# A change to a kernel

A Trainium2 kernel in Tile. Each change is traced through the code before it is run; then its result is given, and at the end why.

## The inputs

From the reference program:

~~~python
kernel_name = 'mk_adj_resnorm_d2_adj_512_050c91'
_drawn_inputs = setup_inputs
def setup_inputs(seed: int = 0):
    np.random.seed(seed)
    _w = jnp.asarray
    def _rec_inputs():
        import jax
        import jax.numpy as jnp
        _gk = jax.random.key(seed)
        x = -0.0002928 + 1 * jax.random.normal(jax.random.fold_in(_gk, 1), (3327, 512), jnp.float32)
        _a = jax.random.bernoulli(jax.random.fold_in(_gk, 2), 0.00961827, (3327, 3327))
        _af = _a.astype(jnp.float32)
        adj = _af
        return x, adj
    x, adj = _rec_inputs()
    def _L0_gnn_setup():
        import jax, jax.numpy as jnp
        import numpy as np
        N = 8192
        D = 512
        L = 2
        NEG_SLOPE = 0.01
        def _gat_layer(x, W, adj):
            proj = x @ W
            Wh, Ws = jnp.split(proj, 2, axis=-1)
            scores = Wh @ Ws.T
            a = jax.nn.softmax(scores, axis=-1) * adj
            out = a @ Wh
            out = out + x
            return jax.nn.leaky_relu(out, NEG_SLOPE)
        key = jax.random.key(seed)
        k1, k2, k3 = jax.random.split(key, 3)
        inputs = jax.random.normal(k1, (N, D), dtype=jnp.float32)
        adj = jax.random.randint(k2, (N, N), 0, 2).astype(jnp.float32)
        W_stack = jax.random.normal(k3, (L, D, 2 * D), dtype=jnp.float32) * (1.0 / np.sqrt(D))
        return {'inputs': inputs, 'adj': adj, 'W_stack': W_stack}
    _L0_gnn_all = _L0_gnn_setup()
    _L0_gnn_in = {k: v for k, v in _L0_gnn_all.items() if k in ('W_stack', )}
    del _L0_gnn_all
    def _L1_gnn_setup():
        import jax, jax.numpy as jnp
        import numpy as np
        def _bin_sign(v):
            return jnp.sign(v)
        def _bin_sign_z(v):
            return jnp.maximum(jnp.sign(v), 0.0)
        key = jax.random.key(seed)
        k1, k2, k3 = jax.random.split(key, 3)
        N, D_IN, D_OUT = (8192, 512, 512)
        x = jax.random.normal(k1, (N, D_IN), dtype=jnp.float32)
        support = jax.random.uniform(k2, (N, N), dtype=jnp.float32)
        weight = jax.random.normal(k3, (D_OUT, D_IN), dtype=jnp.float32)
        return {'x': x, 'support': support, 'weight': weight}
    _L1_gnn_all = _L1_gnn_setup()
    _L1_gnn_in = {k: v for k, v in _L1_gnn_all.items() if k in ('weight', )}
    del _L1_gnn_all
    return {
        "x": x,
        "adj": adj,
        "L0_gnn_W_stack": _L0_gnn_in["W_stack"],
        "L1_gnn_weight": _L1_gnn_in["weight"],
    }
def setup_inputs(seed=0):
    import zlib
    import numpy as np
    out = dict(_drawn_inputs(seed))
    spreads = {}
    factors = {}
    for name, (base, spread) in spreads.items():
        noise = np.random.default_rng([zlib.crc32(name.encode()), seed]).standard_normal(out[name].shape)
        drawn = base * np.exp(spread * noise) if base else spread * noise
        out[name] = jnp.asarray(drawn.astype(out[name].dtype))
    for name, factor in factors.items():
        out[name] = (out[name] * factor).astype(out[name].dtype)
    return out
~~~

## The kernel

This version passes the check below. Parts that the changes do not touch are left out, as marked.

~~~python
from contextlib import ExitStack
import concourse.bass as bass
import concourse.tile as tile
from concourse import mybir
from concourse.bass import ts
from concourse.masks import make_identity
from concourse._compat import with_exitstack
F32 = mybir.dt.float32
F16 = mybir.dt.float16
F8 = mybir.dt.float8e4
BF16 = mybir.dt.bfloat16
I32 = mybir.dt.int32
AF = mybir.ActivationFunctionType
ALU = mybir.AluOpType
AX = mybir.AxisListType
PSUM = bass.MemoryType.PSUM
P = 128
CT = 4
CW = CT * P
B = 32
HW = CW // 2
NEG_SLOPE = 0.01
EPS = 1e-5
FAR = -1e30
FIELD = 1024.0
WHOLE = 12582912.0
B11, T1, T2, B22, T3, B21, T4 = range(7)
QUADS = ((1, 2, 3, 4), ())
ORDER = (11, 3, 8, 23, 16, 14, 12, 9, 22, 1, 20, 25, 4,
# ... lines 30 to 32 left out
EXTRA = (3, 23, 22, 9, 20, 21, 13, 7, 5, 2)
# ... lines 34 to 47 left out
):
    nc = tc.nc
    N, D = x.shape
    L = w_stack.shape[0]
    KD = D // P
    HD = D // 2
    NT = -(-N // P)
    NC = -(-NT // CT)
    NQ = NT // 2
    assert NT % 2 == 0 and D == 4 * P
    def rows(t):
        return min(P, N - t * P)
    def tiles_of(c):
        return range(c * CT, min(NT, (c + 1) * CT))
    def halves_of(c):
        return [g for g in (2 * c, 2 * c + 1) if g < NQ]
    def dense(c):
        return 0 < c and len(halves_of(c)) == 2 and c < NC
    def half_tiles(g):
        return (2 * g, 2 * g + 1)
    def half_cols(g):
        return g * HW, min(HW, N - g * HW)
    keep = ctx.enter_context(tc.tile_pool(name="keep", bufs=1))
    ring = ctx.enter_context(tc.tile_pool(name="ring", bufs=2))
    ops = ctx.enter_context(tc.tile_pool(name="ops", bufs=2))
    small = ctx.enter_context(tc.tile_pool(name="small", bufs=4))
    ps_ch = ctx.enter_context(tc.tile_pool(name="ps_ch", bufs=3, space=PSUM))
    ps_acc = ctx.enter_context(tc.tile_pool(name="ps_acc", bufs=4, space=PSUM))
# ... lines 76 to 78 left out
    def slot(shape, dtype, name):
        return ring.tile(shape, dtype, tag="s", bufs=SBUFS, name=name)
# ... lines 81 to 104 left out
    pad = P - rows(NT - 1)
    there = keep.tile([P, 2], F32, name="there")
    nc.vector.reduce_sum(there[:, 0:1], ident[:, : P - pad], axis=AX.X)
    nc.vector.tensor_scalar(there[:, 1:2], there[:, 0:1], -1.0, -FAR, ALU.add, ALU.mult)
    wh = [keep.tile([P, 3, HD], F32, name=f"wh{q}") for q in range(NQ)]
    x1_d = tc.dram_tile([N, D], F32, name="x1_d")
    h_d = tc.dram_tile([N, D], F32, name="h_d")
    pk_d = tc.dram_tile([P, NT, HD], F16, name="pk_d")
    adj_d = tc.dram_tile([NQ, P, NQ, 2, HW], F8, name="adj_d")
    xs_d = [tc.dram_tile([NQ, P, 7, 2, P], F32, name=f"xs_d{l}") for l in range(L)]
    xq_d = [tc.dram_tile([NQ // 2, 2, P, 13, P], F32, name=f"xq_d{l}") for l in range(L)]
# ... lines 116 to 125 stand in the diff
        cut = r - r % 16
        engines = eng if isinstance(eng, tuple) else (eng,)
        if cut:
            engines[0].dma_start(out=dst[:cut], in_=src[:cut])
        if cut < r:
            engines[-1].dma_start(out=dst[cut:r], in_=src[cut:r])
    def load_laid(eng, dst, src, n):
        full = n // B
        cut = (n - full * B) // 16 * 16
        for a in range(P // B):
            if full:
                eng.dma_start(
                    out=dst[ts(a, B), :full],
                    in_=src[: full * B, ts(a, P)].rearrange("(r v) f -> v r f", v=B),
                )
            for lo, hi in ((0, cut), (cut, n - full * B)):
                if lo < hi:
                    eng.dma_start(
                        out=dst[a * B + lo : a * B + hi, full],
                        in_=src[full * B + lo : full * B + hi, ts(a, P)],
# ... lines 146 to 148 left out
    def copy_out(n, dst, src):
        if n % 2:
            nc.scalar.copy(dst, src)
# ... lines 152 to 154 left out
    def seven(lane, name, multiply, c11, c12, c21, c22):
        pool, tag = lane
        bank, held = {}, {}
# ... lines 158 to 161 left out
        def copied(i, b):
            if not held:
                two = slot([P, 2, HW], F32, f"h_{name}")
                held.update(zip(("p5", "u2"), (two[:, 0], two[:, 1])))
            nc.scalar.copy(held[i], bank[b])
        def add(to, a, b):
            nc.vector.tensor_tensor(to, a, b, ALU.add)
        def seeded():
            bank["X"] = pool.tile([P, HW], F32, tag=tag, name=f"pX_{name}")
# ... lines 171 to 182 left out
    def sums_by(eng, *of):
        return [
            lambda to=to, a=a, b=b, op=op: eng.tensor_tensor(to, a, b, op) for to, a, b, op in of
        ]
    def left_sums(a11, a12, a21, a22, s1, s2, s3, s4, eng=nc.vector):
# ... lines 188 to 198 left out
        for w, _ in todo:
# ... lines 200 to 206 left out
        for do in todo:
            do()
    def weave(*lists):
        at = [
            ((i + 0.5) / len(part), n, do) if callable(do) else (do[0], n, do[1])
            for n, part in enumerate(lists) for i, do in enumerate(part)
        ]
        for _, _, do in sorted(at, key=lambda e: e[:2]):
# ... lines 215 to 223 left out
    def key_sums(l, q, a, xT):
# ... lines 225 to 227 left out
        of = {
# ... lines 229 to 233 left out
    def quad_sums(l, i, pair0, pair1):
        of = (pair0, pair1)
# ... lines 236 to 238 left out
        held = [slot([P, 4, P], F32, f"xh{e}_{l}_{i}") for e in range(2)]
        at = {n: held[n // 4][:, n % 4] for n in range(6)}
# ... lines 241 to 244 left out
        def sub(to, a, b, eng=nc.gpsimd):
            eng.tensor_tensor(to, a, b, ALU.subtract)
        def add(to, a, b, eng=nc.gpsimd):
            eng.tensor_tensor(to, a, b, ALU.add)
        def whole(e, n, src):
            nc.scalar.copy(staged[e][:, n : n + 2], src)
        def one(e, n, src):
            nc.scalar.copy(staged[e][:, n], src)
        def first():
            sub(at["x3"], x_(A22, 1, 0), x_(A22, 0, 0))
            sub(at["x22"], x_(S1, 0, 1), at["x3"])
            sub(at["x5"], x_(A12, 1, 1), x_(A12, 0, 1))
            add(at["x9"], x_(S1, 0, 1), at["x5"])
        def second():
            add(at["x25"], x_(A22, 1, 0), at["x22"])
            add(at["x1"], x_(A12, 1, 1), x_(A21, 1, 1))
            sub(at[0], x_(S3, 0, 0), x_(S4, 0, 0))
            add(at["x13"], at["x9"], at[0])
        def third():
            sub(at["x6"], x_(S4, 0, 1), at[0])
            sub(at[1], x_(A11, 0, 1), x_(A11, 1, 1))
            sub(at["x20"], at["x9"], at[1])
            sub(at["x7"], at[1], at["x13"])
        def fourth():
            sub(at["x18"], x_(S4, 1, 0), at["x7"])
            add(at[2], x_(S1, 0, 0), at["x9"])
            add(at["x19"], x_(S3, 0, 0), at[2])
            sub(at[3], x_(S3, 0, 0), at["x9"])
        def fifth():
            add(at["x23"], x_(A21, 0, 1), at[3])
            sub(at["x12"], at["x23"], x_(A21, 1, 1))
            sub(at["x11"], x_(A11, 1, 0), at["x23"])
            sub(at[4], at[3], x_(S1, 1, 0))
        def sixth():
            add(at["x16"], x_(S1, 0, 0), at[4])
            one(0, 10, x_(S2, 1, 0))
            whole(0, 11, of[1][S3])
            nc.gpsimd.dma_start(out=xq_d[l][i, 0], in_=staged[0][:, :13])
        def seventh():
            sub(at[5], x_(S3, 1, 1), at["x22"])
            sub(at["x17"], at[5], x_(S4, 1, 1))
            whole(1, 7, of[1][A12])
            whole(1, 9, of[1][S1])
            one(1, 11, x_(A21, 0, 1))
# ... lines 289 to 315 stand in the diff
            nc.sync.dma_start(out=w_rows[l, h, k], in_=w_rows_of(l, h, k))
    def transpose_w(l, h, k, lane):
        pool, tag = lane
        pt = pool.tile([P, D], F32, tag=tag, name=f"pwT_{l}_{h}_{k}")
        for d in range(KD):
            nc.tensor.transpose(pt[:, ts(d, P)], w_rows[l, h, d][:, ts(k, P)], ident)
        wT[l, h, k] = slot([P, D], F32, f"wTs_{l}_{h}_{k}")
        nc.scalar.copy(wT[l, h, k], pt)
    def load_w_laid(l, h, t):
        wt = w_laid[l, h, t] = slot([P, KD, P], F32, f"wl{h}_{l}_{t}")
        for a in range(P // B):
            nc.sync.dma_start(
                out=wt[ts(a, B)],
# ... lines 329 to 332 left out
    def turn_w(l, h, t):
        if t == 0:
            for k in range(KD):
                wT[l, h, k] = slot([P, D], F32, f"wTs_{l}_{h}_{k}")
        wt = w_laid.pop((l, h, t))
        for k in range(KD):
            nc.vector.transpose(
                wT[l, h, k].rearrange("p (r c) -> p r c", c=P)[:, :, ts(t, B)],
                wt[:, :, ts(k, B)],
            )
    def sums_w(l):
        wsum_of[l] = ops.tile([P, 4, 2, HD], F32, tag="gb", bufs=1, name=f"wsum_{l}")
        def part(k, half):
            lo, hi = w_rows[l, 0, k], w_rows[l, 0, 2 + k]
            b11, b12, b21, b22 = lo[:, :HD], lo[:, HD:], hi[:, :HD], hi[:, HD:]
            t1, t2, t3, t4 = (wsum_of[l][:, i, k] for i in range(4))
            for to, x1, x2 in ((t1, b12, b11), (t2, b22, t1)) if half == 0 else (
                (t3, b22, b12), (t4, b21, t2)
            ):
                nc.vector.tensor_tensor(to, x1, x2, ALU.subtract)
        return [lambda k=k, half=half: part(k, half) for half in range(2) for k in range(2)]
# ... lines 354 to 365 left out
    def project(l, pre):
# ... lines 367 to 417 left out
        lo, hi = wa[:, 0:2], wa[:, 2:4]
# ... lines 419 to 424 left out
        def left(lo, hi):
            of = {A11: lo[:, :, :HD], A12: hi[:, :, :HD], A21: lo[:, :, HD:], A22: hi[:, :, HD:]}
# ... lines 427 to 429 left out
        def keys(c, a, of):
# ... lines 431 to 434 left out
            def store():
                to = xs_d[l][q]
                eng = nc.sync if q // 2 in QUADS[l] else nc.gpsimd
                for raw in (A11, A12, A22):
                    eng.dma_start(out=to[:, raw], in_=of[raw])
                eng.dma_start(out=to[:, S1 : S2 + 1], in_=of["s12"])
                eng.dma_start(out=to[:, S4 : S3 + 1], in_=of["s34"])
            return todo + [store]
        def project_values(c, a, lane):
            q = c * CT // 2 + a
            of = {}
            b12 = slot([P, HD], F32, f"wb12_{l}_{q}")
# ... lines 447 to 453 left out
            t12 = slot([P, 2, HD], F32, f"t12_{l}_{q}")
            t34 = slot([P, 2, HD], F32, f"t34_{l}_{q}")
            done = right_sums(b11, b12, b21, b22, t12[:, 0], t12[:, 1], t34[:, 0], t34[:, 1])
            for n, (t, e) in enumerate(((t12, 0), (t34, 2))):
                done.insert(
# ... lines 459 to 461 left out
            of_pair[q] = of
            return (
                keys(c, a, of), seven(lane, f"wh_{l}_{q}", multiply, b11, b12, b21, b22), done
            )
        def queries(c, lanes):
            xT = xTs[c]
            if len(halves_of(c)) == 1:
                two = [slot([P, 2, 2, P], F32, f"gt{e}_{l}_{c}") for e in range(2)]
                lo, hi = (slot([P, 2, HW], F32, f"gsp_{l}_{c}_{e}") for e in range(2))
                gs = {B11: lo[:, :, :P], B21: hi[:, :, :P], B22: hi[:, :, P:]}
                gs.update(zip((T1, T2, T3, T4), (t[:, e] for t in two for e in range(2))))
            else:
                gs = {i: slot([P, 2, HW], F32, f"gsp_{l}_{c}_{i}") for i in range(7)}
            def store(*which):
                for i in which:
                    nc.gpsimd.dma_start(out=gs_d[l][c][:, i], in_=gs[i])
            if len(halves_of(c)) == 1:
                def one(e):
                    pg = ps_ch.tile([P, HW], F32, tag="ch", name=f"pg_{l}_{c}_{e}")
                    for k in range(KD):
                        nc.tensor.matmul(
                            pg, m[:, k, ts(e, P)], xT[:, k, :HW],
                            start=(k == 0), stop=(k == KD - 1),
                        )
                    copy_out(e, (lo if e < 2 else hi)[:, e % 2], pg)
                last_sums = right_sums(
                    gs[B11], lo[:, :, P:], *(gs[i] for i in (B21, B22, T1, T2, T3, T4))
# ... lines 489 to 495 stand in the diff
            xr = {B11: lo[:, :, :HW], B21: hi[:, :, :HW], B22: hi[:, :, HW:]}
            for i in (T1, T2, T3, T4):
                xr[i] = slot([P, 2, HW], F32, f"xt_{l}_{c}_{i}")
            sums = right_sums(
                xr[B11], lo[:, :, HW:], *(xr[i] for i in (B21, B22, T1, T2, T3, T4))
            )
            def multiply(et):
# ... lines 503 to 506 left out
                            start=(start and k == 0), stop=(k == 1), skip_group_check=True,
                        )
                return go
            done = [lambda: store(B11, B21, B22)] + right_sums(
                gs[B11], b12, *(gs[i] for i in (B21, B22, T1, T2, T3, T4))
            ) + [lambda: store(T1, T2, T3, T4)]
            one, two = (
                seven(lanes[et], f"g_{l}_{c}_{et}", multiply(et), gs[B11][:, et],
# ... lines 515 to 521 stand in the diff
            run(left_sums(
                *(of[i] for i in (A11, A12, A21, A22, S1, S2, S3, S4)),
                eng=nc.gpsimd if l else nc.vector,
            ))
            if l > 0:
                for e in range(2):
                    nc.scalar.copy(m[:, 2 * e : 2 * e + 2], m_of[l][e])
        chains, pairs_of, of_pair, more_of, rest = {}, {}, {}, {}, []
# ... lines 530 to 532 left out
        if l == 0:
# ... lines 534 to 540 left out
            for do in first + second[:4]:
                do()
                turns.pop(0)()
# ... lines 544 to 546 left out
        else:
            parts = [project_values(0, a, lane) for a, lane in enumerate((ch_lane, acc_lane))]
# ... lines 549 to 553 left out
        for c in range(NC):
            turns = heavy(0.5, rest)
            rest = more_of.pop(c, [])
            if c + 1 < NC:
# ... lines 558 to 572 left out
            else:
                one, two = chains[c]
                pairs = pairs_of[c]
                quad, sums = [], []
                if c in QUADS[l]:
                    quad = quad_sums(l, c, of_pair[2 * c], of_pair[2 * c + 1])
                if len(pairs) == 2:
                    sums = [(0.53 + 0.09 * n, do) for n, do in enumerate(pairs[0][2])]
                rest = pairs[-1][2] + rest
                weave(one + two, sum((part[1] for part in pairs), []), turns, quad, sums)
        run(rest)
    bw = []
    def binary_weight(k, wt):
# ... lines 586 to 588 left out
        nc.vector.scalar_tensor_tensor(sg, wt, 0.0, neg, ALU.is_gt, ALU.subtract)
        bw.append(sg)
    def attention(l, att):
        last = l == L - 1
        steps = [(g, q) for g in range(NQ) for q in range(NQ)]
        ahead = [(c, q, s) for c in range(NC) for q in range(NQ) for s in range(2)]
        sc, top, total, off, adj, acc, gs, xs, ch = ({} for _ in range(9))
        asum, ws, out_, early = {}, {}, {}, {}
        WS = 3
        quads = QUADS[l]
        beside[l] = ps_tr.tile([P, 2, HW], F32, tag="tr", name=f"beside_{l}")
        ga = ops.tile([P, 7, 2, HW], F32, tag="ga", bufs=1, name=f"ga_{l}")
        gb = ops.tile([P, 5, 2, HW], F32, tag="gb", bufs=1, name=f"gb_{l}")
        def query(c, i):
            if c % 2 and i < 5:
                return gb[:, i, :, : len(halves_of(c)) * P]
            return ga[:, i, :, : len(halves_of(c)) * P]
        def query_extra(c, j):
            return (ga if c % 2 else gb)[:, j, :, : len(halves_of(c)) * P]
# ... lines 608 to 615 stand in the diff
            if dense(c) and i in quads:
                nc.sync.dma_start(out=t[:, :13], in_=xq_d[l][i, e])
                xs.update({(c, i, f"x{r}"): t[:, n] for n, r in enumerate(STAGED[e])})
                return
            t = t.rearrange("p (i k) f -> p i k f", k=2)
            nc.sync.dma_start(out=t[:, :4], in_=xs_d[l][q][:, :4])
            nc.sync.dma_start(out=t[:, 4:], in_=xs_d[l][q][:, 4:])
            xs.update({(c, q, a): t[:, a] for a in range(7)})
        def product(c, q, bank, a, b, start):
            if start:
                w = len(halves_of(c)) * P
                ch[bank] = ps_ch.tile([P, w], F32, tag="ch", name=f"p{bank}_{l}_{c}_{q}")
            for k in range(2):
                nc.tensor.matmul(
                    ch[bank], xs[c, q, a][:, k], query(c, b)[:, k],
                    start=(start and k == 0), stop=(k == 1), skip_group_check=True,
                )
        def quad_scores(c, i):
            mine = halves_of(c)
            w = len(mine) * P
            for q in (2 * i, 2 * i + 1):
                for g in mine:
                    sc[g, q] = slot([P, 2, HW], F32, f"s_{l}_{g}_{q}")
            lo, hi = mine[0], mine[-1]
            at = {}
            for e in range(4):
                q = 2 * i + e // 2
                at[f"c{e}0"] = sc[lo, q][:, e % 2, :w]
                at[f"c{e}1"] = sc[hi, q][:, e % 2, HW - w :]
            bank = {}
            def fresh(n):
                at[n] = att.tile([P, w], F32, tag=n, bufs=1, name=f"q{n}_{l}_{c}_{i}")
                return at[n]
            begins = {11: "P", 8: "Q", 3: "R", 24: "S", 10: "T", 17: "V"}
            joins = dict(zip(
                (23, 12, 1, 4, 7, 6, 18, 14, 22, 25, 21, 19, 5, 2, 16, 9, 20, 13, 15, 0),
                "PPPPPPPQQQQQQQRRRRST",
            ))
            def one(r):
                b = begins.get(r) or joins[r]
                if r in begins:
                    bank[b] = ps_ch.tile([P, w], F32, tag="ch", name=f"p{b}_{l}_{c}_{i}")
                if r in QUERY:
# ... lines 659 to 666 stand in the diff
                )
            def keep_as(b, name):
                nc.scalar.copy(at[name] if name[0] == "c" else fresh(name), bank[b])
            def seed(b, name):
                nc.scalar.copy(bank[b], at[name])
            def out(name, b, other):
                nc.vector.tensor_tensor(at[name], bank[b], at[other], ALU.add)
            def more(name):
                nc.vector.tensor_tensor(at[name], at[name], at["u3"], ALU.add)
            place = {r: (n + 0.5) / 6.5 for n, r in enumerate(ORDER)}
            got = [(at_, lambda r=r: one(r)) for r, at_ in place.items()]
            for r, b, name in (
                (11, "P", "c10"), (8, "Q", "c21"), (23, "P", "c11"), (14, "Q", "c31"),
                (22, "Q", "u2"), (1, "P", "c30"), (25, "Q", "u3"), (20, "R", "c01"),
                (4, "P", "c20"), (13, "R", "c00"),
            ):
                got.append((place[r] + 0.03, lambda b=b, name=name: keep_as(b, name)))
            for r, b, name, other in (
                (16, "R", "c10", "c10"), (12, "P", "c31", "c31"), (9, "R", "c11", "c11"),
                (21, "Q", "c10", "c10"), (7, "P", "c00", "c00"), (24, "S", "u3", "u3"),
                (6, "P", "c01", "c01"), (5, "Q", "c01", "c01"), (15, "S", "c20", "c20"),
                (18, "P", "c21", "c21"), (2, "Q", "c11", "c11"), (10, "T", "c21", "c21"),
                (17, "V", "c30", "c30"), (0, "T", "c31", "c31"),
            ):
                got.append((
                    place[r] + 0.082, lambda name=name, b=b, other=other: out(name, b, other)
# ... lines 693 to 704 stand in the diff
                early.setdefault(v + k, []).append((at_ - k, do))
        def maximum(i, q):
            t = sc[i, q]
            if q == NQ - 1 and pad:
                nc.vector.tensor_scalar(
                    t[:, 1], t[:, 1], there[:, 0:1], there[:, 1:2], ALU.mult, ALU.add
                )
            if q == 1:
                top[i] = att.tile([P, 2, HW], F32, tag=f"top{i % 2}", bufs=1,
# ... lines 714 to 717 left out
        def scores(c, q, s):
            if dense(c) and q // 2 in quads:
# ... lines 720 to 722 left out
            mine = halves_of(c)
            if s == 0:
                for i in mine:
                    sc[i, q] = slot([P, 2, HW], F32, f"s_{l}_{i}_{q}")
            w = len(mine) * P
            lo, hi = sc[mine[0], q][:, :, :w], sc[mine[-1], q][:, :, HW - w :]
            c11, c21, c12, c22 = lo[:, 0], lo[:, 1], hi[:, 0], hi[:, 1]
            def copied(name, bank):
                ch[name] = att.tile([P, w], F32, tag=name, bufs=1, name=f"{name}_{l}_{c}_{q}")
                nc.scalar.copy(ch[name], ch[bank])
            def z1():
                product(c, q, "Z", A11, B11, True)
                ch["X"] = ps_ch.tile([P, w], F32, tag="ch", name=f"pX_{l}_{c}_{q}")
                nc.scalar.copy(ch["X"], ch["Z"])
            def y5():
                product(c, q, "Y", S1, T1, True)
# ... lines 739 to 742 left out
            def y3():
                product(c, q, "Y", S4, B22, False)
            def add12():
                nc.vector.tensor_tensor(c12, ch["Y"], ch["u2"], ALU.add)
            def z7():
                product(c, q, "Z", S3, T3, False)
            def add22():
                nc.vector.tensor_tensor(c22, ch["Z"], ch["p5"], ALU.add)
            def x2():
                product(c, q, "X", A12, B21, False)
                nc.scalar.copy(c11, ch["X"])
            def z4():
                product(c, q, "Z", A22, T4, False)
                nc.scalar.copy(c21, ch["Z"])
# ... lines 757 to 772 stand in the diff
            return [
                (0.02, z7), (0.15, add22), (0.35, x2), (0.68, z4),
            ] + [(0.62, lambda i=i: maximum(i, q)) for i in mine[1:]]
        def column_max(g):
            w = HW // B
            part = small.tile([P, w], F32, tag="mxq", bufs=1, name=f"mxq_{l}_{g}")
# ... lines 779 to 812 stand in the diff
            adj[g, q] = at
            def some(j, m, w=HW):
                k = j * N + i0
                if k + m * N <= N * N:
                    return adjT.rearrange("j i -> (j i)")[k : k + m * N].rearrange(
                        "(j i) -> j i", i=N
                    )[:, :w]
                return adjT[j : j + m, i0 : i0 + w]
            j1, j2 = 2 * q * P, (2 * q + 1) * P
            r = rows(2 * q + 1)
# ... lines 823 to 835 left out
        def spread(g):
            nc.scalar.copy(beside[l][:, 0], off[g])
        def shift(g, q):
            s = sc[g, q]
            at = beside[l][:, 0:1]
            nc.vector.tensor_tensor(s, s, at.to_broadcast([P, 2, HW]), ALU.subtract)
        def exponential(g, q):
            if q == 0:
                total[g] = att.tile([P, 2, HW], F32, tag="total", name=f"total_{l}_{g}")
                nc.scalar.activation(total[g], sc[g, q], AF.Exp)
            nc.scalar.activation(sc[g, q], sc[g, q], AF.Exp)
        def running(g, q):
            if q > 0:
                nc.vector.tensor_tensor(total[g], total[g], sc[g, q], ALU.add)
        def masked(g, q):
            s = sc[g, q]
            nc.vector.tensor_tensor(s, s, adj[g, q], ALU.mult)
            sums(g, q, s)
# ... lines 854 to 863 left out
        def exact(g, q):
            at = adj.pop((g, q))
            i = g * NQ + q
            at = at.rearrange("p a i -> p (a i)")
            nc.vector.scalar_tensor_tensor(
                dull, at, 0.0, at, ALU.is_gt, ALU.not_equal, accum_out=cnt[:, i : i + 1],
                saturate=False,
            )
        def sums(g, q, s):
            t = att.tile([P, 3, P], F32, tag="as", bufs=3, name=f"as_{l}_{g}_{q}")
            a11, a21, a12, a22 = s[:, 0, :P], s[:, 0, P:], s[:, 1, :P], s[:, 1, P:]
            s2, s3, s4 = (t[:, i] for i in range(3))
# ... lines 876 to 881 left out
            t = att.tile([P, 4, HD], F32, tag="ws", bufs=WS, name=f"ws_{l}_{g}_{q}")
# ... lines 883 to 892 left out
                    ps_acc.tile([P, 2, HD], F32, tag="acc", name=f"acc_{l}_{g}_{i}")
# ... lines 894 to 907 left out
        def take_out(g, i):
# ... lines 909 to 916 left out
            lo, hi = (out_.get(g) or (None, None))
            if i == 1:
                nc.scalar.copy(s("p1"), acc[g][0][:, 0])
                nc.vector.tensor_tensor(lo[:, :HD], acc[g][0][:, 1], out_["p1"], ALU.add)
            elif i == 3:
                nc.vector.tensor_tensor(s("u2"), acc[g][1][:, 0], out_["p1"], ALU.add)
                nc.vector.tensor_tensor(s("u3"), acc[g][1][:, 1], out_["u2"], ALU.add)
            elif i == 5:
                c12 = lo[:, HD:]
                nc.vector.tensor_tensor(c12, acc[g][2][:, 0], out_["u2"], ALU.add)
                nc.vector.tensor_tensor(hi[:, HD:], acc[g][2][:, 0], out_["u3"], ALU.add)
                nc.vector.tensor_tensor(c12, acc[g][2][:, 1], c12, ALU.add)
            elif i == 6:
                nc.vector.tensor_tensor(hi[:, :HD], acc[g][3][:, 0], out_["u3"], ALU.add)
        def finish(g):
            sm = total[g][:, 0]
            nc.gpsimd.tensor_tensor(sm, sm, total[g][:, 1], ALU.add)
            pz = beside[l][:, 1].rearrange("p (i r) -> p i r", i=2)
            rz = small.tile([P, 2], F32, tag="rz", name=f"rz_{l}_{g}")
            hs = out_.pop(g)
            mine = half_tiles(g)
            held = {}
            def norm():
                for i in range(2):
                    nc.tensor.transpose(pz[:, i], sm[:, ts(i, P)], ident)
                nc.vector.reduce_sum(rz, pz, axis=AX.X)
                nc.vector.reciprocal(rz, rz)
            def fetch(i):
                t = mine[i]
                span = slice(t * P, t * P + rows(t))
                for name, src in (("xres", x1_d), ("x0", x)) if last else (("xres", x),):
# ... lines 948 to 960 stand in the diff
                if last:
                    nc.vector.tensor_tensor(hh[:r], hh[:r], held[i, "x0"][:r], ALU.add)
                load_rows(nc.gpsimd, h_d[span, :] if last else x1_d[span, :], hh, r)
            def sign(i):
                t, hh = mine[i], hs[i]
                r = rows(t)
                st = small.tile([P, 6], F32, tag="bn", name=f"bn_{t}")
                nc.vector.bn_stats(st[:r], hh[:r])
                nc.vector.bn_aggr(mv[:r, t, :], st[:r])
                top_ = att.tile([P, HD], F16, tag="op1", bufs=1, name=f"ba_{t}")
                nc.vector.tensor_scalar(
                    top_[:r], hh[:r, HD:], mv[:r, t, 0:1], FIELD, ALU.is_gt, ALU.mult
                )
                if g < SOON:
                    to = att.tile([P, HD], F16, tag="ou2", bufs=1, name=f"pk_{t}")
                else:
                    to = packed(t)
                nc.vector.scalar_tensor_tensor(
                    to[:r], hh[:r, :HD], mv[:r, t, 0:1], top_[:r], ALU.is_gt, ALU.add
                )
                if g < SOON:
                    nc.gpsimd.dma_start(out=pk_d[:, t], in_=to)
# ... lines 983 to 990 stand in the diff
            ] if g < NQ - 1 else [
                norm, lambda: residual(0), lambda: (sign(0), fetch(1)),
                lambda: residual(1), lambda: sign(1),
            ]
        if last:
            wts = {}
            def load_weight(k):
                wts[k] = ring.tile([P, D], F32, tag="h", name=f"wT_{k}")
                nc.sync.dma_start(out=wts[k], in_=weightT[ts(k, P), :])
            for k in range(KD):
                early[4 * k - 24] = [(0.9, lambda k=k: load_weight(k))]
                early[4 * k - 22] = [(0.7, lambda k=k: binary_weight(k, wts.pop(k)))]
            for n, do in enumerate(checks):
                early.setdefault(NQ * SOON + 2 + n, []).append((0.66, do))
            n0, n1 = len(ahead) - LOOK + 1, len(steps)
            some = part(0, 0, SOON) + part(0, SOON, EARLY)
            for n, e in enumerate(some):
                at = n * (n1 - n0) / len(some)
                early.setdefault(n0 + int(at), []).append(
                    (0.15 + 0.75 * (at - int(at)), lambda e=e: aggregate(*e))
                )
            early.setdefault(n1 - 2, []).append((0.9, lambda: constants(0, NT - 2)))
            for n in range(3):
                early.setdefault(n1 - 4 + n, []).append((0.95, lambda n=n: load_h(n)))
        else:
            end = len(ahead) - LOOK
            parts = []
            for i in range(2 * KD):
                h, t = divmod(i, KD)
                early[end - 22 + 2 * i] = [(0.9, lambda h=h, t=t: load_w_laid(l + 1, h, t))]
                early.setdefault(end - 6 + i, []).append(
# ... lines 1022 to 1044 left out
            def keys_of_first(a):
                of, todo = key_sums(l + 1, a, a, x_first[l + 1])
                run(todo)
                keys_first[l + 1, a] = of, []
            laid, n = [], len(steps)
            for a in range(CT):
                early.setdefault(n - 9 + a, []).append((0.9, lambda a=a: load_first(a)))
                early.setdefault(n - 4 + a // 2, []).append((0.45, lambda a=a: turn_first(a)))
            for a in range(CT // 2):
                early.setdefault(n - 2, []).append((0.6 + a / 10, lambda a=a: keys_of_first(a)))
            for i in range(4):
                early.setdefault(end + 7 + i, []).append((0.65, lambda: parts.pop(0)()))
        first = NQ * (NQ - 3) - 4
        mine = [i for i, e in enumerate(steps) if e[1] % L == l]
        late = [i for i in mine if i >= first][::-1]
        alone = list(range(11 - LOOK, -2, 2))
        room = [i for i, e in enumerate(steps[:first]) if e[1] % L != l and 3 <= e[1] < 10]
# ... lines 1062 to 1064 left out
        blocks = {i: steps[i] for i in mine if i < first}
        blocks.update({i: steps[j] for i, j in zip(places, late)})
        later, after = [], []
        for v in range(-LOOK - 4, len(steps)):
            u = v + LOOK
            if 0 <= v + WS - 1 < len(steps):
                load_ws(*steps[v + WS - 1])
            if 0 <= v + 4 < len(steps):
                load_adj(*steps[v + 4])
            if v + 4 in blocks and (v + 4 < 0 or blocks[v + 4] != steps[v + 4]):
                load_adj(*blocks[v + 4])
            if 0 <= u + 2 < len(ahead):
                c, q, h = ahead[u + 2]
                if h == 0:
                    load_xs(c, q)
            if u == -4:
                load_gs(0, 0, 7)
# ... lines 1082 to 1089 stand in the diff
                    (at, lambda c=c, n=n: load_gs(c + 1, n)) for n, at in ((5, 0.43), (6, 0.8))
# ... lines 1091 to 1111 stand in the diff
                work += values(*steps[v])
            work += early.get(v, [])
            for _, do in sorted(work, key=lambda e: e[0]):
                do()
            if v >= 0 and steps[v][1] == NQ - 1:
                later += finish(steps[v][0])
            if last:
                load_products(v)
        if not last:
            for do in later:
                do()
            return
        some = part(1, 0, EARLY) + part(2, 0, EARLY)
        for n, do in enumerate(later):
            do()
            for e in some[20 * n : 20 * n + 20]:
                aggregate(*e)
        finale(att)
# ... lines 1130 to 1133 left out
    pk, ah, po, whole = {}, {}, {}, {}
    def packed(t):
        return pk[t // 4][:, t % 4]
    def load_products(v):
        n = v - NQ * SOON - NQ
        if n == -1:
            for j in (5, 6):
                pk[j] = slot([P, 4, HD], F16, f"pk_{j}")
            if rows(NT - 1) < P:
                nc.gpsimd.memset(packed(NT - 1), 0.0)
        if 0 <= n < SOON:
            if n % 2 == 0:
                pk[n // 2] = pk.get(n // 2) or slot([P, 4, HD], F16, f"pk_{n // 2}")
# ... lines 1147 to 1156 left out
    def part(g, lo, hi):
# ... lines 1158 to 1166 left out
    def aggregate(g, p, a, e):
        if (p, a, e) == (0, 0, 0):
# ... lines 1169 to 1171 left out
            else:
                whole[g] = pool.tile([P, 2, HW], F32, tag=tag, name=f"agg_{g}")
# ... lines 1174 to 1200 left out
    def checks_of():
# ... lines 1202 to 1217 left out
        def across():
# ... lines 1219 to 1226 left out
    def finale(att):
        near = late["near"]
        def cut(g, e=None):
# ... lines 1230 to 1233 left out
            to, of = (c, whole[g]) if e is None else (c[:, e], po[g][e])
            nc.scalar.activation(to, of, AF.Identity, scale=1.0 / FIELD, bias=near)
        def part_two(g, e=None):
            r, c = r_of[g]
            at = slice(None) if e is None else e
            of = whole[g] if e is None else po[g][e]
# ... lines 1240 to 1248 left out
                pw[t] = ps_acc.tile([P, D], F32, tag="acc", name=f"pxw_{t}")
# ... lines 1250 to 1271 left out
        def scaled(t, *engines, by_act=False):
            r = rows(t)
            h = h_of[t][:r]
            m2, rs = out_of[t]
            nc.vector.reciprocal(rs[:r], rs[:r])
            if by_act:
                nm = small.tile([P, 1], F32, tag="nm", name=f"nm_{t}")
                nc.vector.scalar_tensor_tensor(
                    nm[:r], m2[:r, 0:1], -1.0, rs[:r], ALU.mult, ALU.mult
                )
                nc.scalar.activation(h, h, AF.Identity, scale=rs[:r], bias=nm[:r])
            else:
                nc.vector.tensor_scalar(h, h, m2[:r, 0:1], rs[:r], ALU.subtract, ALU.mult)
            load_rows(engines, out[t * P : t * P + r, :], h, r)
# ... lines 1286 to 1296 left out
        work = [(3.6, lambda: cut(2)), (3.72, lambda: part_two(2))]
# ... lines 1298 to 1331 left out
        for _, do in sorted(work, key=lambda e: e[0]):
# ... lines 1333 to 1348 left out
                pf = ps_acc.tile([P, KD, P], F32, tag="acc", name=f"aggf_{t}")
# ... lines 1350 to 1369 left out
                pg = ps_acc.tile([P, D], F32, tag="acc", name=f"linf_{t}")
# ... lines 1371 to 1382 left out
    for l in range(L):
        with tc.tile_pool(name=f"pre{l}", bufs=1, reuse_waits="tile") as pre:
            with tc.manual_schedule():
                project(l, pre)
        with tc.tile_pool(name=f"att{l}", bufs=2, reuse_waits="tile") as att:
# ... lines 1388 to 1390 left out
def kernel(**inputs):
# ... lines 1392 to 1404 left out
    for name, a in laid.items():
        a = _np.ascontiguousarray(a)
        arrays[f"in_{name}_dram"] = a
        args.append(nc.dram_tensor(f"in_{name}_dram", a.shape, _mybir.dt.from_np(a.dtype), kind="ExternalInput").ap())
    for i, (shape, dtype) in enumerate(_OUTS):
        dt = _mybir.dt.from_np(_np.dtype(dtype))
        args.append(nc.dram_tensor(f"out_{i}_dram", shape, dt, kind="ExternalOutput").ap())
# ... lines 1412 to 1415 left out
~~~

## The check

Each version is built for the chip and then run in the instruction-level simulator with its race detector on. The run must end, and the outputs must be finite and agree with the reference within bounds. A version can fail by a data race, a semaphore race, a deadlock, NaN or inf, wrong values, a read of memory that it has not written, or a refusal by the build. The simulator fills memory that was never written with NaN and refuses most reads of bytes that still belong to an earlier tile. Tile gives a tile its slot at its first write; tiles of one tag take their slots in the order in which the code first writes them, while other ready work may be reordered; a deadlock over slots is found when the kernel is built.

## Change 1, to the kernel above

~~~diff
--- before.py
+++ after.py
@@ -116,10 +116,6 @@
     ws_d = [tc.dram_tile([NQ, P, 4, HD], F32, name=f"ws_d{l}") for l in range(L)]
     gs_d = [
         [tc.dram_tile([P, 7, 2, len(halves_of(c)) * P], F32, name=f"gs_d{l}_{c}")
-         for c in range(NC)] for l in range(L)
-    ]
-    ge_d = [
-        [tc.dram_tile([P, 5, 2, len(halves_of(c)) * P], F32, name=f"ge_d{l}_{c}")
          for c in range(NC)] for l in range(L)
     ]
     def load_rows(eng, dst, src, r):
@@ -289,27 +285,6 @@
             one(1, 12, x_(S3, 0, 0))
             nc.gpsimd.dma_start(out=xq_d[l][i, 1], in_=staged[1][:, :13])
         return [first, second, third, fourth, fifth, sixth, seventh]
-    def query_sums(l, c, gs, b12):
-        w = len(halves_of(c)) * P
-        two = [slot([P, 2, w], F32, f"ge{j}_{l}_{c}") for j in range(5)]
-        at = {r: two[n // 2][:, n % 2] for n, r in enumerate(EXTRA)}
-        def sub(r, a, b):
-            nc.vector.tensor_tensor(at[r], a, b, ALU.subtract)
-        def store(*which):
-            for j in which:
-                nc.gpsimd.dma_start(out=ge_d[l][c][:, j], in_=two[j])
-        return [
-            lambda: sub(23, gs[B11][:, 0], gs[T3][:, 1]),
-            lambda: sub(22, gs[B21][:, 1], gs[T4][:, 0]),
-            lambda: sub(2, gs[T3][:, 1], b12[:, 0]),
-            lambda: sub(5, at[22], gs[B22][:, 1]),
-            lambda: (sub(3, at[22], gs[T3][:, 0]), store(0, 4)),
-            lambda: sub(7, gs[B22][:, 0], gs[T1][:, 1]),
-            lambda: sub(13, at[7], gs[B21][:, 0]),
-            lambda: sub(21, at[23], gs[T4][:, 1]),
-            lambda: sub(20, at[7], gs[B11][:, 1]),
-            lambda: (sub(9, at[21], at[13]), store(1, 2, 3)),
-        ]
     def load_w(l, h):
         for k in range(KD):
             w_rows[l, h, k] = slot([P, D], F32, f"w{h}_{l}_{k}")
@@ -489,7 +464,7 @@
                 )
                 more_of[c] = [lambda: store(B11, B21, B22)] + last_sums + [
                     lambda: store(T1, T2, T3, T4)
-                ] + (query_sums(l, c, gs, lo[:, :, P:]) if QUADS[l] else [])
+                ]
                 return [], [lambda e=e: one(e) for e in range(KD)], []
             b12 = slot([P, 2, HW], F32, f"b12_{l}_{c}")
             lo, hi = xT[:, 0:2], xT[:, 2:4]
@@ -515,7 +490,7 @@
                       b12[:, et], gs[B21][:, et], gs[B22][:, et])
                 for et in range(2)
             )
-            more_of[c] = done + (query_sums(l, c, gs, b12) if dense(c) and QUADS[l] else [])
+            more_of[c] = done
             return sums, one, two
         def sums_m():
             of = left(*m_of[l])
@@ -608,8 +583,30 @@
         def load_gs(c, i, n=1):
             for i in range(i, i + n):
                 nc.sync.dma_start(out=query(c, i), in_=gs_d[l][c][:, i])
-        def load_ge(c, j):
-            nc.sync.dma_start(out=query_extra(c, j), in_=ge_d[l][c][:, j])
+        def extra(c, r):
+            n = EXTRA.index(r)
+            return query_extra(c, n // 2)[:, n % 2]
+        def query_sums(c):
+            def sub(r, a, b, eng=nc.vector):
+                eng.tensor_tensor(extra(c, r), a, b, ALU.subtract)
+            def of(i, k):
+                return query(c, i)[:, k]
+            pool = nc.gpsimd
+            return [
+                (1, 0.74, lambda: sub(23, of(B11, 0), of(T3, 1))),
+                (1, 0.55, lambda: sub(7, of(B22, 0), of(T1, 1), pool)),
+                (2, 0.3, lambda: sub(22, of(B21, 1), of(T4, 0))),
+                (2, 0.74, lambda: sub(21, extra(c, 23), of(T4, 1))),
+                (2, 0.55, lambda: sub(13, extra(c, 7), of(B21, 0), pool)),
+                (3, 0.3, lambda: sub(3, extra(c, 22), of(T3, 0))),
+                (3, 0.74, lambda: sub(9, extra(c, 21), extra(c, 13))),
+                (3, 0.55, lambda: sub(20, extra(c, 7), of(B11, 1), pool)),
+                (4, 0.55, lambda: sub(5, extra(c, 22), of(B22, 1), pool)),
+                (5, 0.55, lambda: sub(2, of(T3, 1), of(B22, 0), pool)),
+                (6, 0.55, lambda: pool.tensor_tensor(
+                    extra(c, 2), extra(c, 2), of(T3, 0), ALU.add
+                )),
+            ]
         def load_xs(c, q):
             i, e = divmod(q, 2)
             t = ops.tile([P, 14, P], F32, tag="xs", name=f"xs_{l}_{c}_{q}")
@@ -659,8 +656,7 @@
                     kind, k = QUERY[r]
                     right = query(c, kind)[:, k]
                 else:
-                    n = EXTRA.index(r)
-                    right = query_extra(c, n // 2)[:, n % 2]
+                    right = extra(c, r)
                 nc.tensor.matmul(
                     bank[b], xs[c, i, f"x{r}"], right, start=r in begins, stop=True,
                     skip_group_check=True,
@@ -693,12 +689,12 @@
                 ))
             got += [
                 (place[21] + 0.09, lambda: seed("Q", "u2")),
-                (place[6] + 0.05, lambda: more("c30")),
+                (place[6] + 0.09, lambda: more("c30")),
                 (4.2, lambda: more("c00")),
             ]
             tops = [(g, q) for q in (2 * i, 2 * i + 1) for g in mine]
             for n, (g, q) in enumerate(tops):
-                place_ = (4.75, 5.35, 5.75, 6.35)[n]
+                place_ = (4.79, 5.49, 5.79, 6.49)[n]
                 got.append((place_, lambda g=g, q=q: maximum(g, q)))
             for at_, do in got:
                 k = int(at_ // 1)
@@ -757,16 +753,13 @@
             if s == 1:
                 after.append((-0.05, lambda: maximum(mine[0], q)))
                 if q == NQ - 1:
-                    whole = column_max(mine[0])
-                    if mine[0] == 0:
-                        early.setdefault(v + 2, []).extend(
-                            (at, whole.pop()[1]) for at in (0.5, 0.2)
-                        )
-                    after.extend(whole)
-                    for i in mine[1:]:
-                        for n, at, (_, do) in zip(
-                            (2, 2, 4, 4), (0.68, 0.68, 0.2, 0.68), column_max(i)
-                        ):
+                    plans = [
+                        ((1, -0.04), (1, 0.2), (2, 0.2), (2, 0.21), (2, 0.5)) if mine[0] == 0
+                        else ((1, -0.04), (1, 0.2), (1, 0.5), (1, 0.51), (1, 0.7)),
+                        ((2, 0.68), (5, 0.83), (6, 0.83), (7, 0.83), (8, 0.83)),
+                    ]
+                    for i, plan in zip(mine, plans):
+                        for (n, at), do in zip(plan, column_max(i)):
                             early.setdefault(v + n, []).append((at, do))
             if s == 0:
                 return [(0.06, z1), (0.31, y5), (0.56, z6), (0.81, y3), (0.94, add12)]
@@ -779,34 +772,42 @@
             quad = small.tile([P, P // B, w], F32, tag="mx4", bufs=1, name=f"mx4_{l}_{g}")
             whole = small.tile([P, w], F32, tag="mx", bufs=1, name=f"mx_{l}_{g}")
             t = top[g]
+            folded, turned = t[:, 0], t[:, 1]
+            copy = nc.vector.tensor_copy if g < 1 else nc.scalar.copy
+            def offsets():
+                off[g] = att.tile([P, HW], F32, tag="off", bufs=1, name=f"off_{l}_{g}")
+                return off[g]
             def fold():
-                nc.vector.tensor_tensor(t[:, 0], t[:, 0], t[:, 1], ALU.max)
+                nonlocal folded
+                if g % 2:
+                    folded = att.tile([P, HW], F32, tag="fold", bufs=1, name=f"fold_{l}_{g}")
+                nc.vector.tensor_tensor(folded, t[:, 0], t[:, 1], ALU.max)
             def turn():
-                nc.vector.transpose(t[:, 1], t[:, 0])
+                nonlocal turned
+                if g % 2:
+                    turned = offsets()
+                nc.vector.transpose(turned, folded)
                 nc.vector.reduce_max(
-                    part, t[:, 1].rearrange("p (r u) -> p r u", u=B), axis=AX.X
+                    part, turned.rearrange("p (r u) -> p r u", u=B), axis=AX.X
                 )
             def across():
-                copy = nc.vector.tensor_copy if g < 2 else nc.scalar.copy
                 for a in range(P // B):
                     copy(quad[:B, a], part[ts(a, B)])
                 nc.vector.reduce_max(
                     whole[:B], quad[:B].rearrange("p a r -> p r a"), axis=AX.X
                 )
+            def along():
                 for a in range(1, P // B):
                     copy(whole[ts(a, B)], whole[:B])
             def back():
-                off[g] = att.tile([P, HW], F32, tag="off", bufs=1,
-                                  name=f"off_{l}_{g}")
+                to = off[g] if g % 2 else offsets()
                 nc.vector.transpose(
-                    off[g].rearrange("p (r u) -> p r u", u=B),
+                    to.rearrange("p (r u) -> p r u", u=B),
                     whole.unsqueeze(2).to_broadcast([P, w, B]),
                 )
                 if half_cols(g)[1] < HW:
-                    nc.vector.memset(off[g][:, half_cols(g)[1] :], -FAR)
-                if g == 0:
-                    spread(g)
-            return [(-0.04, fold), (0.2, turn), (0.5, across), (0.7, back)]
+                    nc.vector.memset(to[:, half_cols(g)[1] :], -FAR)
+            return fold, turn, across, along, back
         def load_adj(g, q):
             i0, n = half_cols(g)
             at = att.tile([P, 2, HW], F32, tag="adj", bufs=4, name=f"adj_{l}_{g}_{q}")
@@ -948,13 +949,18 @@
                     xr = ring.tile([P, D], F32, tag="xr", name=f"{name}_{l}_{t}")
                     load_rows(nc.sync, xr, src[span, :], rows(t))
                     held[i, name] = xr
+            def scaled(i):
+                r = rows(mine[i])
+                nc.vector.scalar_tensor_tensor(
+                    hs[i][:r], hs[i][:r], rz[:r, i : i + 1], held[i, "xres"][:r],
+                    ALU.mult, ALU.add,
+                )
             def residual(i):
                 t, hh = mine[i], hs[i]
                 r = rows(t)
                 span = slice(t * P, t * P + r)
-                nc.vector.scalar_tensor_tensor(
-                    hh[:r], hh[:r], rz[:r, i : i + 1], held[i, "xres"][:r], ALU.mult, ALU.add
-                )
+                if last:
+                    scaled(i)
                 nc.vector.scalar_tensor_tensor(
                     hh[:r], hh[:r], NEG_SLOPE, hh[:r], ALU.mult, ALU.max
                 )
@@ -983,8 +989,11 @@
             fetch(0)
             wait = [lambda: None] if g == NQ - 2 else []
             if not last:
-                return wait + [norm, lambda: residual(0), lambda: fetch(1), lambda: None,
-                               lambda: residual(1)]
+                fetch(1)
+                return wait + [
+                    norm, lambda: scaled(0), lambda: residual(0), lambda: scaled(1),
+                    lambda: residual(1),
+                ]
             return wait + [
                 norm, lambda: residual(0), lambda: sign(0), lambda: fetch(1), lambda: None,
                 lambda: residual(1), lambda: sign(1),
@@ -1082,8 +1091,9 @@
             c, i = divmod(u, 2 * NQ)
             if 0 <= c < NC - 1 and 20 <= i < 25:
                 load_gs(c + 1, i - 20)
-            if dense(c) and 1 <= i < 6 and quads:
-                load_ge(c, i - 1)
+            if dense(c) and i == 0 and quads:
+                for n, at, do in query_sums(c):
+                    early.setdefault(v + n, []).append((at, do))
             work, after = after, []
             if 0 <= c < NC - 1 and i == 2 * NQ - 1:
                 work += [
@@ -1091,21 +1101,25 @@
                 ]
             if 0 <= v + 3 < len(steps):
                 s3 = steps[v + 3]
-                work += [(0.0, lambda: shift(*s3)), (0.12, lambda: exponential(*s3))]
+                at = 0.0
+                if not any(s3):
+                    at = 0.24
+                    work.append((0.1, lambda: spread(0)))
+                work += [(at, lambda: shift(*s3)), (at + 0.12, lambda: exponential(*s3))]
                 if s3[1] == NQ - 1 and s3[0] + 1 < NQ:
                     work.append((0.9, lambda: spread(s3[0] + 1)))
             if 0 <= v + 2 < len(steps):
                 s2 = steps[v + 2]
-                work += [(0.2, lambda: running(*s2)), (0.4, lambda: masked(*s2))]
+                work += [(0.2, lambda: running(*s2)), (0.4 if last else 0.48, lambda: masked(*s2))]
             if v + 2 in blocks:
                 of = blocks[v + 2]
                 work += [
                     (0.6, lambda: narrow(*of)), (0.61, lambda: degrees(*of)),
-                    (0.62, lambda: exact(*of)),
+                    (0.62 if last else 0.66, lambda: exact(*of)),
                 ]
                 after.append((0.5, lambda of=of: keep_blocks(*of)))
-            if later:
-                work += [(0.7, later.pop(0))]
+            if later and (last or v + 2 not in blocks or v > len(steps) - NQ):
+                work += [(0.7 if last else 0.8, later.pop(0))]
             if 0 <= u < len(ahead):
                 work += scores(*ahead[u])
             if v >= 0:
~~~

### Trace

1. Diff, in order.
- `ge_d` and the project-time `query_sums` go, with five ring tiles per dense chunk and both `more_of` entries.
- `load_ge` is replaced by `extra` and an attention-time `query_sums`, writing `ga`/`gb` on VectorE and GpSimd.
- `quad_scores` reads `extra(c, r)`; `more("c30")` and the quad maxima move slightly later.
- `column_max` becomes five parts with plans, an SBUF tag "fold" (bufs=1), and `off` written in `turn` for odd g.
- `finish` gains `scaled`; for layer 0, `fetch(1)` moves to the front.
- The loop replaces `load_ge` with early entries, moves `spread(0)`, shifts some positions and gates `later.pop(0)`.

2. Shapes. N=3327 gives NT=26, NQ=13, NC=7, 26 ahead-steps per chunk and 169 steps. `dense(c)` holds for c=1..5; only layer 0 has quads. The removed `ge_d` has no surviving reader: `query_extra` is now filled by `extra` alone.

3. Is every extra written before its first product? Entries land at i=1..6 of the chunk: 23 and 7 at 1; 22, 21 and 13 at 2; 3, 9 and 20 at 3; 5 at 4; 2 at 5 and 6. `scores` routes `q // 2 in quads` to a left-out branch; the first quad owns q=2, whose first step is i=4. There `ORDER` puts r=3 at 0.23, r=23 at 0.54, r=9 at 1.15, r=22 at 1.31 and r=20 at 1.62. All are ready. r=5 is not among the 13 printed entries, so it comes no earlier than 2.08 after i=4, against a write at i=4.55.

4. Is r=2 late enough? Its final write is at 6.55, 2.55 after i=4, so its place index must be at least 17. The remaining entries are left out, but the `out` list follows the order of its products where that is printed: 2 stands behind 21, 7, 24, 6, 5, 15 and 18. That gives at least index 20, or 3.15. No fault is visible.

5. Are the values the same? Old r=2 was T3[1] − b12[0]. `sums_w` shows the pattern t3 = b22 − b12, so b12[0] = B22[0] − T3[0], and T3[1] − B22[0] + T3[0] is equal up to rounding. The other nine formulas match line for line. Order inside the chain holds: 23 before 21, 7 before 13 and 20, 22 before 3 and 5, and both 21 and 13 before 9.

6. Does an extra overwrite a live query? Odd c keeps queries 0-4 in `gb`, 5-6 in `ga[5:7]` and extras in `ga[0:5]`; even c keeps queries in `ga` and extras in `gb`. The region being written held chunk c−1's queries, last read at i=25. The next chunk's `load_gs` starts at i=20, while the last quad starts at i=16 and its last product is at 3.92, hence 19.92. Query rows 5 and 6 are loaded at i=25 (0.43 and 0.8), before `sub(22)` reads T4 at i=2. GpSimd touches SBUF only, which is legal; cross-engine order comes from tile tracking.

7. `column_max` parts. It returns five functions and each plan has five pairs. For mine[0], maximum runs at −0.05 and fold at −0.04 of the next step. For mine[1], maximum is at 0.62 and fold at 0.68 two steps later. `mxq`, `mx4` and `mx` are single slots: mine[0] ends at step +1 or +2, and mine[1]'s turn starts at +5, so there is no overlap. `nonlocal` gives `turn` the folded tile. For odd g, `top` is released after fold, before maximum(q=1) of the next chunk at its i=3. `whole` is written in all four 32-row blocks by `across` and `along` before `back` reads it.

8. The single `off` slot. Old code needed g=0's `back` (u=27) before shift at v=−3, so LOOK is at least 31; `back` for g=0 still lands at u=27, 0.5. Spread(0) now runs at v=−3, 0.1, with shift at 0.24 and exponential at 0.36, so `beside` is written first. Odd g takes the slot at u=26c+30, 0.83, later than the old 26c+29, 0.68, so spread(2c) gets more room for c ≥ 1. Spread(0) itself is now later than it was: for LOOK 31 to 33 it still precedes. For a larger LOOK the VectorE write would wait on an ACT copy. Odd `back` at u=26c+33 is v ≤ 26c+2, before spread(2c+1) at 26c+9.

9. The gated `later` list. Layer 0 queues five calls per group (six for g = 11) and fetches both `xr` tiles at once; tag "xr" has two ring slots. Pops happen only where `v + 2 not in blocks`. Below index 126, even q are always blocks. A 13-step window leaves six odd-q positions, less those used by `places`. Late blocks number 23 (indices from 126). With LOOK=31, `alone` has 9 entries, so up to 14 fall on odd steps over about ten groups, leaving four or five pops per window.

10. Does a backlog lock? After four pops, norm, scaled(0), residual(0) and scaled(1) are done and both `xr` slots are free, so the next fetches pass. A larger backlog would make the next `fetch(1)` wait on the sync queue for a later `scaled(1)`. That queue also carries the `xs` loads, which run only two steps ahead, so a delay of about four steps could close a cycle. How `places` selects from `room` is left out, so such a backlog is not shown. From index 126 on nothing gates the pops, and the last 12 steps are ungated.

11. `scaled` and `residual`. For layer 0 the residual no longer scales and `scaled(i)` stands before it in the list; for the last layer `residual` calls `scaled` itself. Both keep rz written by `norm` first. Each element is scaled once.

12. Space. "fold" adds 1 KiB per partition in `att`; a full total cannot be formed. Loop names `n`, `at` and `do` are reassigned, but the visible lambdas bind their own arguments or run in the same iteration.

13. Weighing. Extras, offsets and residual arithmetic all close on printed lines. The riskiest new access is the early `fetch(1)` into the two-slot "xr" ring under the gated pops; it closes where four pops per window reach `scaled(1)` before the next `finish`. The remaining doubt is a slot deadlock if the unseen `places` lines crowd the odd steps. The forecast is a pass.

Verdict before the run: it passes the check (chance of passing: 69 in 100).

### Result

The version deadlocked.

~~~text
DeadlockException: Deadlock detected!
Tile h_0_5_4145 (needed by I-4175, InstTensorTensor from kernel.py::928) is waiting for a slot of tag 'h' of pool 'ring' (bufs=2); all of that tag's slots are held by h_0_3_3544, h_0_4_4144.
Tile acc_0_3_2_4196 (needed by I-4226, InstMatmult from kernel.py::898) is waiting for a slot of tag 'acc' of pool 'ps_acc' (bufs=4); all of that tag's slots are held by acc_0_2_2_3595, acc_0_2_3_3596, acc_0_3_0_4194, acc_0_3_1_4195.
Tile ws_0_3_3_4234 (needed by I-4235, InstDMACopy from kernel.py::884) is waiting for a slot of tag 'ws' of pool 'att0' (bufs=3); all of that tag's slots are held by ws_0_3_0_4080, ws_0_3_1_4128, ws_0_3_2_4187.
If the tiles on a line above must be live at the same time, raise bufs= for their tag or give some of them another tag.
  line 1426, in kernel: with _tile.TileContext(nc) as tc:
~~~

## Trying a fix

The first line says that `h_0_5`, of group 2, waits for a slot of the two-slot tag `h`; `h_0_3`, of group 1, and its own partner `h_0_4` hold both. The `ws` numbers 4128 and 4187 bracket 4145 and place the write at v=38. `h_0_3` is freed only by `residual(1)`, the fifth call queued at v=25. The change pops a call here only where `v + 2 not in blocks`: v=27, 29, 31, 33, 35 and, at 0.8, v=38, less the odd steps that `places` takes, likely two or more. The fifth call then falls behind the take-out, while the `acc` and `ws` lines are its followers. A repair must guarantee all five pops before q=12. More slots would leave the backlog, so a drain deadline in the gate serves every window, and the `xr` ring too.

~~~diff
--- before.py
+++ after.py
@@ -1119,5 +1119,8 @@
                 ]
                 after.append((0.5, lambda of=of: keep_blocks(*of)))
-            if later and (last or v + 2 not in blocks or v > len(steps) - NQ):
+            if later and (
+                last or v + 2 not in blocks or v > len(steps) - NQ
+                or steps[v][1] + len(later) >= NQ - 2
+            ):
                 work += [(0.7 if last else 0.8, later.pop(0))]
             if 0 <= u < len(ahead):
~~~

The added term forces a pop once q plus the queue length reaches 11. Five calls therefore start at q=6 at the latest and end by q=10, two steps before the take-out that needs `h`. Both `xr` tiles are also free before the next `finish`. No memory is added, and the order inside the list stays. The remaining risk is a second fault hidden behind this deadlock, in the new `fold` and `off` timing or in the query extras. Chance of passing: 83 in 100.

The patched version passed the check.

The run confirms that a drain deadline ends the deadlock; the patched version was not run on a chip. It cures the fault for the check and gives up part of the gate: some late calls share a step with a block. "A repair must guarantee all five pops before q=12" is too strong: `residual(1)` need only precede the second tile's write. That `places` took odd steps rests on left-out lines.

## Why change 1 failed

A tile that needs a reused slot can be written only after the last use of the tile that frees it. The slot rule lets other ready work be reordered, but the message shows that here the write of `h_0_5` was not passed by the waiting calls that still used `h_0_3`. Before the change, a bare `if later:` popped a call at every step, so the queue emptied long before the next group's tiles were written.

On a chip. The build stops while the instructions are being ordered, so no program exists and nothing reaches a chip.

The trace in hindsight. The forecast of a pass was wrong. Step 10 asked "Does a backlog lock?" and tested only the "xr" ring: "After four pops, norm, scaled(0), residual(0) and scaled(1) are done and both `xr` slots are free". No step asked which other tiles the waiting calls hold.

Printed code showed the deadline. `hs = out_.pop(g)` hands `take_out`'s tiles to `residual`, so group g's tiles must be written before `finish(g)`, thirteen steps after the previous one. `slot` has its own tag, but the "h" tag takes the two slots of `ring`, which one group fills.

Step 9's "four or five pops per window" against five queued calls already meant a possible shortfall. Its six odd positions include the one where v+2 is at q=1 of the next group, a pop at 0.8 of the very last step.

Step 13 therefore weighed the wrong resource. Its remaining doubt, a slot deadlock if the `places` lines crowd the odd steps, was of the right kind but was not traced to the "h" tag.

To carry over. When a change delays or gates deferred calls, count the pops available before the first write that needs a held slot and compare them with the calls up to the last use of the tile that holds it. Do so for every tile the queued calls still hold, not only the newly moved loads.
